# A change to a kernel

A Trainium2 kernel in raw Bass. Each change is traced through the code before it is run; then its result is given, and at the end why.

## The inputs

From the reference program:

~~~python
kernel_name = 'mk_adj_preln_d4_adj_r2_9f3f6d'
~~~

The reference program's inputs, by name, type and shape:

~~~text
x: float32 [8, 1024, 64]
adj: float32 [1024, 1024]
L0_gnn_H: float32 [1024, 64]
L0_gnn_W: float32 [64, 64]
L0_gnn_W_ind: float32 [64, 64]
L0_gnn_a_node: float32 [64]
L0_gnn_a_gn: float32 [64]
L0_gnn_a_ge: float32 [64]
L0_gnn_fcW: float32 [64, 128]
L0_gnn_fcb: float32 [128]
L0_gnn_av: float32 [128]
L1_gnn_W: float32 [64, 64]
L1_gnn_a: float32 [128]
L2_gnn_net_params: float32 [8192]
L3_gnn_Wh: float32 [8, 64, 128]
L3_gnn_bh: float32 [8, 128]
L3_gnn_W_out: float32 [1024, 64]
L3_gnn_b_out: float32 [64]
~~~

## The kernel

This version passes the check below. Parts that the changes do not touch are left out, as marked.

~~~python
from contextlib import ExitStack, contextmanager
import concourse.bass as bass
from concourse import mybir
ALU = mybir.AluOpType
ACT = mybir.ActivationFunctionType
F32 = mybir.dt.float32
F32R = mybir.dt.float32r
BF16 = mybir.dt.bfloat16
AX = mybir.AxisListType.X
P = 128
# ... lines 11 to 16 stand in the diff
EPS = 1.0e-5
ZERO_COL = -2.0 ** 100
class Chain:
    def __init__(self, eng, sem, base=0):
        self.eng, self.sem, self.base, self.n = eng, sem, base, 0
    def __call__(self, ins):
        self.n += 1
        ins.then_inc(self.sem, 1)
        self.eng.wait_ge(self.sem, self.base + self.n)
@contextmanager
def fresh_semaphores(nc):
    before = nc.snapshot_sems()
    yield
    nc.clear_and_free_semaphores(nc.allocated_since(before))
    nc.all_engine_barrier()
class Mem:
    pass
def layer_norm(nc, m, name, g):
    with ExitStack() as ctx:
        rows = B * NT
        mean = ctx.enter_context(nc.sbuf_tensor(name + "_mean", [P, rows], F32))
        var = ctx.enter_context(nc.sbuf_tensor(name + "_var", [P, rows], F32))
        sq = ctx.enter_context(nc.sbuf_tensor(name + "_sq", [P, rows, F], F32))
        step = nc.alloc_semaphore(name + "_step")
        centred = nc.alloc_semaphore(name + "_centred")
        squared = nc.alloc_semaphore(name + "_squared")
        var_ready = nc.alloc_semaphore(name + "_var_ready")
        std_ready = nc.alloc_semaphore(name + "_std_ready")
        x = m.x[:].rearrange("p t b f -> p (t b) f")
        h = m.h[:].rearrange("p t b f -> p (t b) f")
        parts = 4
        rp = rows // parts
        cleared = nc.alloc_semaphore(name + "_cleared")
        loaded = nc.alloc_semaphore(name + "_loaded")
        block = ctx.enter_context(nc.Block())
        @block.gpsimd
        def _(pool):
            for w in g.clear:
                pool.memset(w[:], 0.0).then_inc(cleared, 1)
        @block.sync
        def _(sp):
            sp.wait_ge(cleared, len(g.clear))
            for place, src in g.loads:
                sp.dma_start(place, src).then_inc(loaded, 16)
            sp.wait_ge(loaded, 16 * len(g.loads))
        @block.vector
        def _(dve):
            link = Chain(dve, step)
            for q in range(parts):
                r = slice(q * rp, (q + 1) * rp)
                link(dve.tensor_reduce(mean[:, r], x[:, r, :], AX, ALU.add))
                link(dve.tensor_scalar(mean[:, r], mean[:, r], 1.0 / F, None, ALU.mult))
                dve.tensor_tensor(h[:, r, :], x[:, r, :],
                                  mean[:, r].unsqueeze(2).to_broadcast([P, rp, F]),
                                  ALU.subtract).then_inc(centred, 1)
            for q in range(parts):
                r = slice(q * rp, (q + 1) * rp)
                dve.wait_ge(squared, q + 1)
                ins = dve.tensor_reduce(var[:, r], sq[:, r, :], AX, ALU.add)
                link(ins)
            dve.tensor_scalar(var[:], var[:], 1.0 / F, EPS, ALU.mult, ALU.add).then_inc(var_ready, 1)
            dve.wait_ge(std_ready, 1)
            link(dve.reciprocal(var[:], var[:]))
            dve.wait_ge(centred, parts)
            dve.scalar_tensor_tensor(out=h, in0=h, scalar=0.0,
                                     in1=var[:].unsqueeze(2).to_broadcast([P, rows, F]),
                                     op0=ALU.max, op1=ALU.mult)
        @block.scalar
        def _(act):
            for q in range(parts):
                r = slice(q * rp, (q + 1) * rp)
                act.wait_ge(centred, q + 1)
                act.activation(sq[:, r, :], h[:, r, :], ACT.Square).then_inc(squared, 1)
            act.wait_ge(var_ready, 1)
            act.activation(var[:], var[:], ACT.Sqrt).then_inc(std_ready, 1)
def split(nc, ctx, name, shape):
    return (ctx.enter_context(nc.sbuf_tensor(name + "_hi", shape, F32R)),
            ctx.enter_context(nc.sbuf_tensor(name + "_lo", shape, F32R)))
def empty_rows(nc, m):
    with ExitStack() as ctx:
# ... lines 97 to 110 left out
        def _(dve):
# ... lines 112 to 118 left out
            dve.tensor_scalar(sign[:], top[:], 0.0, -1.0, ALU.is_gt, ALU.mult).then_inc(found, 1)
            dve.wait_ge(found, 2)
            dve.wait_ge(counted, 1)
            dve.scalar_tensor_tensor(out=m.row_scale[:], in0=m.ps_score[:, 0, 0:NT * B]
                                     .rearrange("p (t b) -> p t b", b=B), scalar=0.0,
                                     in1=sign[:], op0=ALU.is_gt, op1=ALU.mult)
            dve.wait_ge(turned, 1)
            dve.tensor_scalar(m.marks[:], m.ps_score[:, 1, :], ZERO_COL, None, ALU.mult)
# ... lines 127 to 139 left out
def last_attention(nc, m, w, d, x_saved):
# ... lines 141 to 144 left out
    Q = 32
    NB = N // Q
    RING = 4
    with ExitStack() as ctx:
        def sb(n, shape, dt=F32):
            return ctx.enter_context(nc.sbuf_tensor(f"{name}_{n}", shape, dt))
# ... lines 151 to 155 left out
        x_rep = sb("x_rep", [P, 2, NB, F])
# ... lines 157 to 161 left out
        row_inv = sb("row_inv", [P, 2, NT])
# ... lines 163 to 165 left out
        share = sb("share", [P, HALF])
# ... lines 167 to 176 left out
        fold = sb("fold", [P, F])
# ... lines 178 to 206 left out
        z_ready = sem("z_ready")
# ... lines 208 to 234 left out
        def wide(lo):
            return m.ps_low[:, lo:lo + 2, :].rearrange("p a n -> p (a n)")
# ... lines 237 to 248 left out
        def _(sp):
# ... lines 250 to 262 left out
            def load_bias():
                sp.dma_start(out_bias[:], d["L3_gnn_b_out"].rearrange("(a f) -> a f", a=1).to_broadcast([P, F]))\
# ... lines 265 to 268 left out
            def spread_flags(b):
# ... lines 270 to 272 left out
                sp.dma_start(col_wide[:].rearrange("p i t -> p (i t)"),
                             col_rows[b].rearrange("(a p) t -> a (p t)", a=1).to_broadcast([P, N]))\
# ... lines 275 to 288 left out
            def load_marks(b):
                sp.dma_start(m.marks[:], mark_rows[b].rearrange("(a n) -> a n", a=1).to_broadcast([P, N]))\
# ... lines 291 to 299 left out
            for g in range(UNITS + 2):
                if g < HEAD_UNITS:
                    sp.wait_ge(inv_ready, g + 1)
                    sp.dma_start(inv_rows[g % 2], row_inv[:, g % 2, :]).then_inc(inv_stored, 16)
# ... lines 304 to 306 left out
                    sp.dma_start(inv_cols[:].rearrange("p i t -> p (i t)"),
                                 inv_rows[g % 2].rearrange("(a p) t -> a (p t)", a=1).to_broadcast([P, N]))\
# ... lines 309 to 337 left out
        def _(pe):
            def turn_rows(n, part, bank):
                for k in range(4):
                    t = 4 * part + k
                    for c in range(2):
                        ins = pe.matmul(m.ps_low[c * F:(c + 1) * F, bank, k * P:(k + 1) * P],
                                        m.h[:, t, n, :], m.ident[:], start=True, stop=True)
                return ins
            def rows_of_out(b):
                pe.wait_ge(out_added, (HEADS - 1) * (b + 1))
                for t in range(NT):
                    c, k = t // 2, t % 2
                    ins = pe.matmul(m.ps_low[k * F:(k + 1) * F, 1, c * P:(c + 1) * P], m.h[:, t, b, :],
                                    m.ident[:], start=True, stop=True)
                ins.then_inc(rows_turned, 1)
            def project(g):
# ... lines 354 to 359 left out
                for half in range(2):
                    for k in range(2):
                        ins = pe.matmul(m.ps_low[:, y_banks(g) + half, :], gram[k][:, g % HEADS, :],
                                        xs[:, g // HEADS % 2, half * HALF:(half + 1) * HALF],
                                        start=(k == 0), stop=(k == 1))
                ins.then_inc(y_ready, 1)
            def score(i):
# ... lines 367 to 373 left out
                for half in range(2):
                    for k in range(2):
                        ins = pe.matmul(m.ps_score[:, i % 2, half * HALF:(half + 1) * HALF],
                                        xs[:, batch_of(g) % 2, t * P:(t + 1) * P],
                                        y[g % 2][k][:, half * HALF:(half + 1) * HALF],
                                        start=(k == 0), stop=(k == 1))
                ins.then_inc(scores_ready, 1)
            def values(g, part):
                if part == 0:
                    if g >= HEAD_UNITS:
                        pe.wait_ge(out_rows_loaded, 16 * P // Q * (g - HEAD_UNITS + 1))
                    elif g % HEADS == 0:
                        pe.wait_ge(rows_loaded, 16 * P // Q * (g // HEADS + 1))
                    pe.wait_ge(tile_turned, (g + 1) * NT)
                    if g:
                        pe.wait_ge(hidden_read, g)
                    if g + 2 < UNITS:
                        pe.wait_ge(y_copied, g + 3)
                for b in range(part * NB // 4, (part + 1) * NB // 4):
                    c = b % 2
                    for a in range(P // Q):
                        ins = pe.matmul(m.ps_low[c * F:(c + 1) * F, a, 0:NT * Q],
                                        x_rep[a * Q:(a + 1) * Q, batch_of(g) % 2, b, :],
                                        weights_t[a * Q:(a + 1) * Q, g % 2, b, :, :],
                                        start=(b == c), stop=(b == NB - 2 + c))
                if part == 3:
                    ins.then_inc(values_ready, 1)
            def head_out(g):
# ... lines 402 to 404 left out
                for half in range(2):
                    ins = pe.matmul(m.ps_low[:, half, :], wz[:, g % HEADS, :],
                                    z[:, half * HALF:(half + 1) * HALF], start=True, stop=True)
                ins.then_inc(hidden_ready, 1)
            def final_rows(g):
                pe.wait_ge(z_ready, g + 1)
                pe.wait_ge(out_taken, HEAD_UNITS)
                for t in range(NT):
                    ins = pe.matmul(m.ps_low[:, 0, t * F:(t + 1) * F], z[:, t * P:(t + 1) * P], fold[:],
                                    start=True, stop=True)
                ins.then_inc(hidden_ready, 1)
            def project_out(g):
                pe.wait_ge(hidden_done, g + 1)
                pe.wait_ge(z_ready, g + 2)
                for half in range(2):
                    ins = pe.matmul(m.ps_low[half * F:(half + 1) * F, 0, :], wo[:, g % HEADS, :],
                                    hidden[:, half * HALF:(half + 1) * HALF],
# ... lines 422 to 427 left out
            for h in range(HEADS):
# ... lines 429 to 431 left out
                pe.matmul(m.ps_low[:, h % 2, 0:P], w2, w2, start=True, stop=True).then_inc(gram_ready, 1)
# ... lines 433 to 437 left out
            for g in range(UNITS + 2):
                n, u = g // HEADS + 1, g % HEADS
                for t in range(NT):
# ... lines 441 to 451 left out
                    if 2 <= t < 6 and 1 <= g <= UNITS:
                        values(g - 1, t - 2)
                    if t == 6 and n < B and u in (3, 4):
                        pe.wait_ge(z_ready, g)
                        turn_rows(n, u - 3, prep_bank(n, u - 3)).then_inc(x_turned, 1)
                    if t == 6 and turn_back(g) is not None:
                        pe.wait_ge(z_ready, g)
# ... lines 459 to 461 left out
                    if t == 7 and g + 2 < UNITS:
                        if g:
                            pe.wait_ge(z_ready, g)
# ... lines 465 to 468 left out
        def _(dve):
            def split_rows(n, part):
                dve.wait_ge(x_hi_ready, 2 * n + part + 1)
                cols = slice(part * HALF, (part + 1) * HALF)
                dve.tensor_tensor(xs[F:P, n % 2, cols], m.ps_low[F:P, prep_bank(n, part), :],
# ... lines 474 to 478 left out
            def build_mask(i):
# ... lines 480 to 484 left out
                dve.tensor_tensor(masks[:, t % 4:t % 4 + 2, :], m.mask[:, t:t + 2, :],
                                  col_mask[:, b % 2, :].unsqueeze(1).to_broadcast([P, 2, N]), ALU.min)\
# ... lines 487 to 508 left out
            def leaky(g):
                dve.wait_ge(hidden_read, g + 1)
                dve.scalar_tensor_tensor(out=hidden[:], in0=hidden[:], scalar=0.01, in1=hidden[:],
                                         op0=ALU.mult, op1=ALU.max).then_inc(hidden_done, 1)
            def invert(g):
# ... lines 514 to 517 left out
                dve.reciprocal(row_inv[:, g % 2, :], row_sum[:, g % 2, :]).then_inc(inv_ready, 1)
                if g >= HEAD_UNITS:
                    dve.wait_ge(inv_ready, g + 1)
                    dve.tensor_scalar(inv_high[:, g % 2, :], row_inv[:, g % 2, :], 0.99, None, ALU.mult)\
                       .then_inc(scales_ready, 1)
                    dve.tensor_scalar(inv_low[:, g % 2, :], row_inv[:, g % 2, :], 0.01, None, ALU.mult)\
# ... lines 524 to 526 left out
            for h in range(HEADS):
                dve.wait_ge(gram_hi, h + 1)
                dve.tensor_tensor(gram[1][:, h, :], m.ps_low[:, h % 2, 0:P], gram[0][:, h, :],
# ... lines 530 to 552 left out
        def _(act):
            def round_rows(n, part):
                act.wait_ge(x_turned, 2 * n + part + 1)
                act.copy(xs[:, n % 2, part * HALF:(part + 1) * HALF],
                         m.ps_low[:, prep_bank(n, part), :]).then_inc(x_hi_ready, 1)
            def round_y(g):
# ... lines 559 to 562 left out
                if g >= HEAD_UNITS:
                    act.copy(xs[0:F, g % 2, :], m.ps_low[0:F, 2:4, :].rearrange("p a n -> p (a n)"))
# ... lines 565 to 577 left out
            def copy_z(g):
# ... lines 579 to 581 left out
                act.copy(z[:].rearrange("p (t a j) -> p a t j", t=NT, a=P // Q),
                         m.ps_low[:, :, 0:NT * Q].rearrange("p a (t j) -> p a t j", j=Q)).then_inc(z_ready, 1)
# ... lines 584 to 589 left out
            def final_activate(g):
# ... lines 591 to 597 left out
                for t in range(NT):
                    cols = slice(t * F, (t + 1) * F)
                    act.activation(hidden[:, cols], m.ps_low[:, 0, cols], ACT.Relu,
                                   scale=inv_high[:, g % 2, t:t + 1])
                    ins = act.activation(share[:, cols], m.ps_low[:, 0, cols], ACT.Identity,
                                         scale=inv_low[:, g % 2, t:t + 1])
                ins.then_inc(hidden_read, 1)
            def take_out(g):
# ... lines 606 to 609 left out
                if g % HEADS == 0:
                    act.copy(m.h[:, :, g // HEADS, :], m.ps_low[:, 0, :].rearrange("p (t f) -> p t f", f=F))\
                        .then_inc(out_taken, 1)
                else:
                    act.copy(share[:], m.ps_low[:, 0, :]).then_inc(out_taken, 1)
# ... lines 615 to 620 left out
            def take_rows(b):
                act.wait_ge(rows_turned, b + 1)
                act.copy(m.h[:, :, b, :].rearrange("p (h c) f -> p h c f", h=2),
                         m.ps_low[:, 1, :].rearrange("p (c h f) -> p h c f", h=2, f=F)).then_inc(rows_back, 1)
            round_rows(0, 0)
            round_rows(0, 1)
            for h in range(HEADS):
                act.wait_ge(gram_ready, h + 1)
                act.copy(gram[0][:, h, :], m.ps_low[:, h % 2, 0:P]).then_inc(gram_hi, 1)
# ... lines 630 to 658 left out
        def _(pool):
# ... lines 660 to 671 left out
            def normalise(g):
                pool.wait_ge(z_ready, g + 1)
                pool.wait_ge(inv_spread, 16 * (g + 1))
                rows = z[:].rearrange("p (t i) -> p t i", t=NT)
                pool.tensor_tensor(rows, rows, inv_cols[:].rearrange("p i t -> p t i"), ALU.mult)\
# ... lines 677 to 687 left out
            def shift_rows(b):
# ... lines 689 to 693 left out
                pool.tensor_tensor(shifted[:], m.h[:, :, b, :], out_bias[:].unsqueeze(1).to_broadcast([P, NT, F]),
                                   ALU.add).then_inc(rows_shifted, 1)
            def find_empty(b):
                pool.wait_ge(flag_step, b + 1)
                pool.tensor_scalar(col_flag[:, b, :], largest[:, b, :], 0.0, NEG, ALU.is_equal, ALU.mult)\
                    .then_inc(flags_ready, 1)
                pool.tensor_scalar(row_flag[:, b, :], largest[:, b, :], 0.0, -1.0, ALU.is_gt, ALU.mult)\
                    .then_inc(flags_ready, 1)
            def add_x(g):
# ... lines 703 to 708 left out
                pool.tensor_tensor(x, x, hidden[:, 0:HALF], ALU.add).then_inc(final_ready, 1)
            pool.tensor_tensor(fold[:], m.ident[:, 0:F], m.ident[:, F:P], ALU.add)
# ... lines 711 to 771 left out
def mix(nc, m, ctx, name, values, finish, act_finish=None):
# ... lines 773 to 777 left out
    with ExitStack() as inner:
# ... lines 779 to 782 left out
        def _(act):
            for t in range(NT):
                act.copy(hi[:, t, :], values(t)).then_inc(rounded, 1)
# ... lines 786 to 798 left out
        def _(dve):
            for t in range(NT):
                dve.wait_ge(rounded, t + 1)
                dve.tensor_tensor(lo[:, t, :], values(t), hi[:, t, :], ALU.subtract).then_inc(parted, 1)
# ... lines 803 to 805 left out
class Weights:
    def __init__(self, nc, ctx, name):
        self.nc, self.ctx, self.name, self.clear, self.loads = nc, ctx, name, [], []
    def buffer(self, n, shape):
        return self.ctx.enter_context(self.nc.sbuf_tensor(f"{self.name}_{n}", shape, F32))
    def load(self, place, src):
        self.loads.append((place, src))
    def blocks(self, n, width, parts):
        w = self.buffer(n, [P, width])
        self.clear.append(w)
        for row, col, src in parts:
            self.load(w[row:row + src.shape[0], col:col + src.shape[1]], src)
        return w
def hypergraph_weights(nc, ctx, d):
    g = Weights(nc, ctx, "hyp")
    g.w = g.blocks("w", 2 * P + 2, [
        (0, 0, d["L0_gnn_W"]), (F, F, d["L0_gnn_W"]),
        (0, P, d["L0_gnn_W_ind"]), (F, P + F, d["L0_gnn_W_ind"])])
    g.fc_w = g.blocks("fc_w", 2 * P, [(0, 0, d["L0_gnn_fcW"]), (F, P, d["L0_gnn_fcW"])])
    g.w_t = g.buffer("w_t", [F, 2, F])
    g.vecs = g.buffer("vecs", [F, 4])
    g.fc_b, g.av = g.buffer("fc_b", [P, 1]), g.buffer("av", [P, 1])
    g.member_rows = g.buffer("member_rows", [P, NT, F])
    g.member_cols = g.buffer("member_cols", [P, N])
    for k in range(2):
        g.load(g.w_t[:, k, :], d["l0_wt"])
        g.load(g.member_cols[k * F:(k + 1) * F, :], d["h_t"])
    g.load(g.vecs[:, 0:3], d["l0_vecs"])
    g.load(g.member_rows[:], d["h_rows"])
    g.load(g.fc_b[:], d["L0_gnn_fcb"].rearrange("(f a) -> f a", a=1))
    g.load(g.av[:], d["L0_gnn_av"].rearrange("(f a) -> f a", a=1))
    return g
def graph_attention_weights(nc, ctx, d):
    g = Weights(nc, ctx, "gat")
    g.w = g.blocks("w", P + 4, [(0, 0, d["l1_wt"]), (F, F, d["l1_wt"])])
    g.w_rows = g.buffer("w_rows", [F, 2, F])
    g.a_cols = g.buffer("a_cols", [F, 2])
    for k in range(2):
        g.load(g.w_rows[:, k, :], d["L1_gnn_W"])
    g.load(g.a_cols[:], d["l1_a"])
    return g
def graph_weights(nc, ctx, d):
    g = Weights(nc, ctx, "gl")
    g.w = [g.blocks(f"w{r}", P, [(0, 0, d["L2_w"][r]), (F, F, d["L2_w"][r])]) for r in range(2)]
    return g
def last_weights(nc, ctx, d):
    g = Weights(nc, ctx, "hid")
    g.weights_t = g.buffer("weights_t", [P, 2, N // 32, NT, 32])
    g.wh_t = g.weights_t[:, 0, 0:4, :, :].rearrange("p a (h k) i -> p (a h) (k i)", k=4)\
        .rearrange("p h (k f) -> p h k f", k=2)
    g.wz = g.buffer("wz", [P, HEADS, HID])
    g.wo = g.buffer("wo", [HID, HEADS, F])
    g.bias = g.buffer("bias", [HID, HEADS])
    for k in range(2):
        g.load(g.wh_t[:, :, k, :], d["wh_t"].rearrange("h d f -> d h f"))
        g.load(g.wz[k * F:(k + 1) * F, :, :], d["L3_gnn_Wh"].rearrange("h f d -> f h d"))
    g.load(g.wo[:], d["L3_gnn_W_out"].rearrange("(h d) f -> d h f", d=HID))
    g.load(g.bias[:], d["bh_t"])
    return g
def graph_layer(nc, m, g):
    with ExitStack() as ctx:
        for r in range(2):
            with ExitStack() as part:
                zw = part.enter_context(nc.sbuf_tensor(f"gl{r}_zw", [P, NT, B, F], F32))
                project(nc, m, part, f"gl{r}_p", g.w[r][:], P, [
                    (0, P, lambda q, t: zw[:, t, 2 * q:2 * q + 2, :].rearrange("p a f -> p (a f)"))])
                def finish(dve, t, ps):
                    h = m.h[:, t, :, :].rearrange("p b f -> p (b f)")
                    x = m.x[:, t, :, :].rearrange("p b f -> p (b f)")
                    if r == 0:
                        return dve.tensor_scalar(h, ps, 0.0, None, ALU.max)
                    return dve.scalar_tensor_tensor(out=x, in0=ps, scalar=0.0, in1=x,
                                                    op0=ALU.max, op1=ALU.add)
                mix(nc, m, part, f"gl{r}_m", lambda t: zw[:, t, :, :].rearrange("p b f -> p (b f)"), finish)
def graph_attention_layer(nc, m, g):
    name = "gat"
    TILES = B * NT
# ... lines 883 to 888 stand in the diff
        def sem(n):
            return nc.alloc_semaphore(f"{name}_{n}")
        w, w_rows, a_cols, width = g.w, g.w_rows, g.a_cols, P + 4
        wh = sb("wh", [P, NT, B, F])
        e12 = sb("e12", [P, NT, B // 2, 4])
        pick = sb("pick", [P, B, P], F32R)
        fold = sb("fold", [P, F])
        e2_flat = sb("e2_flat", [P, N])
        e2_parts = sb("e2_parts", [P, N], F32R)
        with ExitStack() as prep:
            ready = nc.alloc_semaphore("gat_ready")
            block = prep.enter_context(nc.Block())
            @block.gpsimd
            def _(pool):
                pool.memset(e2_flat[:], 0.0)
                pool.tensor_tensor(fold[:], m.ident[:, 0:F], m.ident[:, F:P], ALU.add)
            @block.tensor
            def _(pe):
                rows = w_rows[:].rearrange("o a f -> o (a f)")
                pe.matmul(m.ps_misc[:, 0, 0:2], rows, a_cols[:], start=True, stop=True).then_inc(ready, 1)
            @block.vector
            def _(dve):
                dve.tensor_tensor(pick[:], m.ident[:, 0:B].unsqueeze(2).to_broadcast([P, B, P]),
                                  m.ident[:, F:F + B].unsqueeze(2).to_broadcast([P, B, P]), ALU.add)
                dve.wait_ge(ready, 1)
                for k in range(2):
                    half = slice(k * F, (k + 1) * F)
                    dve.tensor_scalar(w[half, P + k:P + k + 1], m.ps_misc[half, 0, 0:1], 0.8, None, ALU.mult)
                    dve.tensor_scalar(w[half, P + 2 + k:P + 3 + k], m.ps_misc[half, 0, 1:2], 0.2, None,
                                      ALU.mult)
        with ExitStack() as part:
            project(nc, m, part, "gat_p", w[:], width, [
                (0, P, lambda q, t: wh[:, t, 2 * q:2 * q + 2, :].rearrange("p a f -> p (a f)")),
                (P, P + 4, lambda q, t: e12[:, t, q, :])])
        ring = m.h[:].rearrange("p (r t) b f -> p r (t b f)", r=RING)
        weights_t = sb("weights_t", [P, 2, NB, NT, Q])
        x_rep = sb("x_rep", [P, 2, NB, F])
        e2_wide = sb("e2_wide", [P, 2, N])
        e2_cols = sb("e2_cols", [P, B * NT])
        e2_turned = sb("e2_turned", [B * NT, P])
        neg_max = sb("neg_max", [P, 2, NT])
        row_sum = sb("row_sum", [P, 2, NT])
        row_inv = sb("row_inv", [P, 2, NT])
        z = m.marks
        v, v_pos = e2_flat[:, 0:HALF], e2_flat[:, HALF:N]
        v_exp = sb("v_exp", [P, HALF])
        row_space = nc.dram_tensor("gat_row_space", (B, N, F), F32).ap()
        e2_space = nc.dram_tensor("gat_e2_space", (B, N), F32).ap()
        e2_gathered = sem("e2_gathered")
        e2_across = sem("e2_across")
        e2_taken = sem("e2_taken")
        e2_saved = sem("e2_saved")
        e2_loaded = sem("e2_loaded")
        e2_spread = sem("e2_spread")
        e2_hi = sem("e2_hi")
        e2_split = sem("e2_split")
        banks_open = sem("banks_open")
        rows_saved = sem("rows_saved")
        rows_loaded = sem("rows_loaded")
        bent = sem("bent")
        scores_ready = sem("scores_ready")
        masked_ready = sem("masked_ready")
        exp_ready = sem("exp_ready")
        tile_turned = sem("tile_turned")
        values_ready = sem("values_ready")
        z_ready = sem("z_ready")
        inv_ready = sem("inv_ready")
        rows_out = sem("rows_out")
        v_ready = sem("v_ready")
        v_bent = sem("v_bent")
        step = sem("step")
        added = sem("added")
        block = ctx.enter_context(nc.Block())
        @block.sync
        def _(sp):
            def spread_e2(u):
                if u:
                    sp.wait_ge(e2_spread, 16 * u)
                if u >= 2:
                    sp.wait_ge(bent, (u - 1) * NT)
                sp.dma_start(e2_wide[:, u % 2, :],
                             e2_space[u].rearrange("(a n) -> a n", a=1).to_broadcast([P, N])).then_inc(e2_spread, 16)
            def load_rows(u):
                sp.dma_start(row_space[u].rearrange("(t p) f -> p t f", p=P), wh[:, :, u, :])\
                  .then_inc(rows_saved, 16)
                sp.wait_ge(rows_saved, 16 * (u + 1))
                if u:
                    sp.wait_ge(rows_loaded, 16 * P // Q * u)
                if u >= 2:
                    sp.wait_ge(values_ready, u - 1)
                for a in range(P // Q):
                    sp.dma_start(x_rep[a * Q:(a + 1) * Q, u % 2, :, :],
                                 row_space[u].rearrange("(b c) f -> c b f", c=Q)).then_inc(rows_loaded, 16)
            sp.wait_ge(e2_taken, 1)
            sp.dma_start(e2_space.rearrange("b (t p) -> (b t) p", p=P), e2_turned[:]).then_inc(e2_saved, 16)
            sp.wait_ge(e2_saved, 16)
            spread_e2(0)
            for k in range(2):
                sp.dma_start(e2_flat[k * F:k * F + B, :], e2_space).then_inc(e2_loaded, 16)
            spread_e2(1)
            load_rows(0)
            load_rows(1)
            for u in range(2, B):
                spread_e2(u)
                load_rows(u)
        @block.tensor
        def _(pe):
            def add_row(i):
                u = i // NT
                if i == 0:
                    pe.wait_ge(e2_split, 1)
                pe.wait_ge(bent, i + 1)
                for half in range(2):
                    cols = slice(half * HALF, (half + 1) * HALF)
                    ins = pe.matmul(m.ps_score[:, i % 2, cols], pick[:, u, :], e2_parts[:, cols],
                                    start=False, stop=True)
                ins.then_inc(scores_ready, 1)
            def open_banks(i):
                if i >= 2:
                    pe.wait_ge(masked_ready, i - 1)
                for half in range(2):
                    cols = slice(half * HALF, (half + 1) * HALF)
                    ins = pe.matmul(m.ps_score[:, i % 2, cols], pick[:, 0, :], m.adj_t[:, 0, cols],
                                    start=True, stop=False)
                ins.then_inc(banks_open, 1)
            def values(u, part):
# ... lines 1015 to 1036 stand in the diff
              .then_inc(e2_across, 1)
            for i in range(2):
                open_banks(i)
            for i in range(3):
# ... lines 1041 to 1057 stand in the diff
                u, t = i // NT, i % NT
                dve.wait_ge(scores_ready, i + 1)
                if i >= RING:
                    dve.wait_ge(tile_turned, i - RING + 1)
                dve.tensor_tensor_reduce(ring[:, i % RING, :], m.ps_score[:, i % 2, :], m.mask[:, t, :], -1.0,
                                         HUGE, ALU.add, ALU.min,
                                         neg_max[:, u % 2, t:t + 1]).then_inc(masked_ready, 1)
            def turn_tile(i):
                u, t = i // NT, i % NT
                dve.wait_ge(exp_ready, i + 1)
                if t == 0 and u >= 2:
                    dve.wait_ge(values_ready, u - 1)
                dve.transpose(weights_t[:, u % 2, :, t, :],
                              ring[:, i % RING, :].rearrange("p (b j) -> p b j", j=Q)).then_inc(tile_turned, 1)
# ... lines 1072 to 1085 stand in the diff
            dve.tensor_tensor(e2_parts[F:P, :], e2_flat[F:P, :], e2_parts[F:P, :], ALU.subtract)\
               .then_inc(e2_split, 1)
            mask_tile(0)
            mask_tile(1)
            for u in range(B + 2):
                for t in range(NT):
                    i = u * NT + t
                    if 0 < i <= TILES:
# ... lines 1094 to 1100 stand in the diff
        @block.scalar
        def _(act):
            def bend(i):
                u, t = i // NT, i % NT
                if t == 0:
                    act.wait_ge(e2_spread, 16 * (u + 1))
                act.wait_ge(banks_open, i + 1)
                act.activation(m.ps_score[:, i % 2, :], e2_wide[:, u % 2, :], ACT.Relu, scale=4.0,
                               bias=e12[:, t, u // 2, u % 2:u % 2 + 1]).then_inc(bent, 1)
            def exp_tile(i):
                u, t = i // NT, i % NT
                act.wait_ge(masked_ready, i + 1)
                act.activation(ring[:, i % RING, :], ring[:, i % RING, :], ACT.Exp, scale=-1.0,
                               bias=neg_max[:, u % 2, t:t + 1],
                               accum_out=row_sum[:, u % 2, t:t + 1]).then_inc(exp_ready, 1)
# ... lines 1116 to 1122 stand in the diff
                act.wait_ge(v_ready, u + 1)
                if u:
                    act.wait_ge(added, u)
                act.activation(v_exp[:], v, ACT.Exp).then_inc(v_bent, 1)
                act.activation(v_pos, v, ACT.Relu).then_inc(v_bent, 1)
            act.wait_ge(e2_across, 1)
            act.copy(e2_turned[:], m.ps_low[0:B * NT, 0, 0:P]).then_inc(e2_taken, 1)
            bend(0)
            bend(1)
            act.wait_ge(e2_loaded, 32)
            act.copy(e2_parts[:], e2_flat[:]).then_inc(e2_hi, 1)
            bend(2)
            for u in range(B + 2):
                for t in range(NT):
                    i = u * NT + t
                    if i < TILES:
# ... lines 1139 to 1147 stand in the diff
            for u in range(B):
                link = Chain(pool, step, 2 * u)
                x = m.x[:, :, u, :]
                pool.wait_ge(v_bent, 2 * u + 2)
                link(pool.tensor_scalar(v_exp[:], v_exp[:], 1.0, -1.0, ALU.min, ALU.add))
                link(pool.tensor_tensor(v_exp[:], v_exp[:], v_pos, ALU.add))
                pool.tensor_tensor(x, x, v_exp[:].rearrange("p (t f) -> p t f", f=F), ALU.add).then_inc(added, 1)
def hypergraph_layer(nc, m, g):
    name = "hyp"
    EN = F
    with ExitStack() as ctx:
        def sb(n, shape, dt=F32):
            return ctx.enter_context(nc.sbuf_tensor(f"{name}_{n}", shape, dt))
        w, width, w_t, vecs, fc_b, av = g.w, 2 * P + 2, g.w_t, g.vecs, g.fc_b, g.av
        member_rows, member_cols = g.member_rows, g.member_cols
        fc_w = g.fc_w[:].rearrange("p (k f) -> p k f", k=2)
        an_w = sb("an_w", [P, 2, P])
        ones = sb("ones", [P, P])
        members = sb("members", [P, N])
        edge_mask = sb("edge_mask", [P, N])
        node_mask = sb("node_mask", [P, NT, EN])
        linked = sb("linked", [P, NT])
        rank = sb("rank", [P, N])
        slots = sb("slots", [P, 1])
        slots_int = sb("slots_int", [P, 1], mybir.dt.int32)
        edge_rows = sb("edge_rows", [P, B, F])
        picks = sb("picks", [P, B * F + 18], F32R)
        picks_neg = sb("picks_neg", [P, B * F], F32R)
        ident_r = sb("ident_r", [P, P], F32R)
        best = sb("best", [P, NT, B])
        h1 = sb("h1", [P, NT, B, F])
        gate = sb("gate", [P, NT, B])
        coef_sum = sb("coef_sum", [P, NT, B])
        minus_one = sb("minus_one", [P, 1])
        neighbours = sb("neighbours", [P, NT, B, F])
        with ExitStack() as part:
            def psb(n, shape, dt=F32):
                return part.enter_context(nc.sbuf_tensor(f"{name}_{n}", shape, dt))
            def sem(n):
                return nc.alloc_semaphore(f"{name}_{n}")
            counts = psb("counts", [P, NT])
            total = psb("total", [P, N])
            upper = psb("upper", [F, 2, EN])
            folded, step = sem("folded"), sem("stepa")
            counted, filled, ranked, triangle = sem("counted"), sem("filled"), sem("ranked"), sem("triangle")
            block = part.enter_context(nc.Block())
            @block.gpsimd
            def _(pool):
                pool.memset(upper[:], 1.0).then_inc(triangle, 1)
                pool.wait_ge(triangle, 1)
                pool.affine_select(out=upper[:], in_=upper[:], compare_op=ALU.is_gt, fill=0.0, base=0,
                                   pattern=[[0, 2], [1, EN]], channel_multiplier=-1).then_inc(triangle, 1)
            @block.tensor
            def _(pe):
                rows = w_t[:].rearrange("o a f -> o (a f)")
                pe.matmul(m.ps_misc[:, 0, 0:P], rows, vecs[:, 0:1].to_broadcast([F, P]),
                          start=True, stop=True)
                pe.matmul(m.ps_misc[:, 1, 0:1], rows, vecs[:, 1:2], start=True, stop=True)\
                  .then_inc(folded, 1)
                pe.wait_ge(filled, 1)
                for half in range(2):
                    cols = slice(half * HALF, (half + 1) * HALF)
                    ins = pe.matmul(m.ps_score[:, 0, cols], ones[0:EN, :], members[0:EN, cols],
                                    start=True, stop=True)
                ins.then_inc(counted, 1)
                pe.wait_ge(filled, 2)
                pe.wait_ge(triangle, 2)
                for half in range(2):
                    cols = slice(half * HALF, (half + 1) * HALF)
                    ins = pe.matmul(m.ps_score[:, 1, cols], upper[:].rearrange("p a e -> p (a e)"),
                                    rank[0:EN, cols], start=True, stop=True)
                ins.then_inc(ranked, 1)
            @block.vector
            def _(dve):
# ... lines 1222 to 1231 left out
                link(dve.tensor_scalar(edge_mask[:], member_cols[:], 0.0, NEG, ALU.is_le, ALU.mult))
                link(dve.tensor_scalar(node_mask[:], member_rows[:], 0.0, NEG, ALU.is_le, ALU.mult))
# ... lines 1234 to 1239 left out
                link(dve.scalar_tensor_tensor(out=total[:], in0=total[:], scalar=float(EN),
                                              in1=m.ps_score[:, 0, :], op0=ALU.mult, op1=ALU.add))
# ... lines 1242 to 1244 left out
                link(dve.scalar_tensor_tensor(out=rank[:], in0=m.ps_score[:, 1, :], scalar=1.0,
                                              in1=rank[:], op0=ALU.add, op1=ALU.mult))
                dve.tensor_scalar(rank[:], rank[:], -1.0, None, ALU.add)
        with ExitStack() as part:
# ... lines 1249 to 1252 left out
            def psb(n, shape, dt=F32):
                return part.enter_context(nc.sbuf_tensor(f"{name}_{n}", shape, dt))
# ... lines 1255 to 1268 left out
            def _(pe):
                def spread_scores(b):
                    if b >= 2:
                        pe.wait_ge(copied, b - 1)
                    for half in range(2):
                        cols = slice(half * HALF, (half + 1) * HALF)
# ... lines 1275 to 1333 left out
            def _(dve):
                link = Chain(dve, step)
                def mask(b):
                    dve.wait_ge(copied, b + 1)
                    s = score[:, b % 2, :]
                    link(dve.scalar_tensor_tensor(out=s, in0=s, scalar=0.2, in1=s, op0=ALU.mult,
# ... lines 1340 to 1344 left out
                def scale(b):
                    dve.wait_ge(summed, b + 1)
                    dve.tensor_scalar(edge_rows[:, b, :], m.ps_misc[:, b % 2, 0:F],
                                      row_sum[:, b:b + 1], None, ALU.mult).then_inc(scaled, 1)
# ... lines 1349 to 1365 left out
        with ExitStack() as part:
            def psb(n, shape, dt=F32):
                return part.enter_context(nc.sbuf_tensor(f"{name}_{n}", shape, dt))
# ... lines 1369 to 1409 left out
            def _(pe):
# ... lines 1411 to 1414 left out
                for b in range(B):
                    ins = pe.transpose(m.ps_score[0:F, b // 4, HALF + (b % 4) * P:HALF + (b % 4 + 1) * P],
# ... lines 1417 to 1428 left out
                pe.matmul(m.ps_turn[:, 1, :].rearrange("p (b e) -> p b e", b=B), av[:].to_broadcast([P, P]), hidden[:, :, 0:EN],
                          start=True, stop=True).then_inc(scored, 1)
            @block.vector
            def _(dve):
# ... lines 1433 to 1437 left out
                dve.tensor_copy(rows_t[:].rearrange("p (a b) e -> p a (b e)", a=2),
                                m.ps_score[0:F, :, 0:HALF]).then_inc(copied, 1)
                dve.tensor_copy(elus_t[:].rearrange("p (a b) e -> p a (b e)", a=2),
                                m.ps_score[0:F, :, HALF:N]).then_inc(copied, 1)
                dve.wait_ge(scored, 1)
                link(dve.tensor_scalar(pick_all[:, 0:B * F], flat, 1.0, None, ALU.add))
                link(dve.tensor_scalar(neg_all[:], flat, -1.0, None, ALU.mult))
# ... lines 1445 to 1452 left out
                for t in range(NT):
                    ins = dve.tensor_tensor(table[:, t, :, :], edge_scores,
                                            node_mask[:, t, :].unsqueeze(1).to_broadcast([P, B, EN]),
# ... lines 1456 to 1458 left out
        with ExitStack() as part:
            def psb(n, shape, dt=F32):
                return part.enter_context(nc.sbuf_tensor(f"{name}_{n}", shape, dt))
# ... lines 1462 to 1482 left out
            def along(v, t):
                return v[:, t, :].unsqueeze(2).to_broadcast([P, B, F])
            def by_batch(v):
                return v.rearrange("p (b f) -> p b f", b=B)
            def row_banks(t):
                if t % 3 == 2:
                    return m.ps_turn[:, 0, :], m.ps_turn[:, 1, :]
                return m.ps_score[:, t % 3, 0:HALF], m.ps_score[:, t % 3, HALF:N]
# ... lines 1491 to 1531 left out
            def _(pool):
# ... lines 1533 to 1536 left out
                with pool.Fori(0, slot_count(pool)) as k:
# ... lines 1538 to 1541 left out
                    for t in range(NT):
                        pool.wait_ge(share_ready, k * NT + t + 1)
                        s = share[:, t % 4, :]
                        pool.tensor_tensor(by_batch(s), by_batch(s), along(pool_coef, t), ALU.mult)\
# ... lines 1546 to 1550 left out
            def _(dve):
# ... lines 1552 to 1559 left out
                with dve.Fori(0, slot_count(dve)) as k:
# ... lines 1561 to 1565 left out
                    dve.scalar_tensor_tensor(out=coef[:], in0=coef[:], scalar=0.0,
                                             in1=linked[:].unsqueeze(2).to_broadcast([P, NT, B]),
                                             op0=ALU.min, op1=ALU.mult).then_inc(coef_asked, 1)
# ... lines 1569 to 1571 left out
                    def scale_away(t):
# ... lines 1573 to 1575 left out
                        dve.tensor_tensor(by_batch(diff[:, t % 2, :]), by_batch(row_banks(t)[1]),
                                          along(beta, t), ALU.mult).then_inc(diff_ready, 1)
# ... lines 1578 to 1589 left out
                    link(dve.tensor_tensor(coef[:], coef[:], small[:, :, 16:17].to_broadcast([P, NT, B]),
                                           ALU.mult))
# ... lines 1592 to 1604 left out
        with ExitStack() as part:
            def divide(dve, t, ps):
                return dve.tensor_scalar(neighbours[:, t, :, :].rearrange("p b f -> p (b f)"), ps,
                                         m.deg_inv[:, t:t + 1], None, ALU.mult)
# ... lines 1609 to 1611 left out
def mix_pair(nc, m, name, neighbours, coef_sum, fc_w, fc_b, av):
    with ExitStack() as ctx:
        def sb(n, shape, dt=F32):
            return ctx.enter_context(nc.sbuf_tensor(f"{name}_{n}", shape, dt))
# ... lines 1616 to 1628 left out
        def _(pe):
# ... lines 1630 to 1650 left out
            for b in range(B):
                q = b // 2
                for s in range(2):
# ... lines 1654 to 1657 left out
                    for half in range(2):
                        cols = slice(half * HALF, (half + 1) * HALF)
# ... lines 1660 to 1680 left out
        def _(dve):
# ... lines 1682 to 1684 left out
            link(dve.tensor_tensor(h, h, coef_sum[:].unsqueeze(3).to_broadcast([P, NT, B, F]), ALU.mult))
            link(dve.tensor_scalar(h, h, -1.0, None, ALU.add))
            dve.nop().then_inc(ready, 1)
            def copy_turned(q, i):
# ... lines 1689 to 1692 left out
                dve.tensor_copy(turned[:, q % 2, s, half * HALF:(half + 1) * HALF],
# ... lines 1694 to 1715 left out
            link(dve.tensor_tensor(neighbours[:], neighbours[:],
                                   first[:].unsqueeze(3).to_broadcast([P, NT, B, F]), ALU.mult))
# ... lines 1718 to 1734 left out
def prepare_graph(nc, m, adj):
    with ExitStack() as ctx:
# ... lines 1737 to 1756 left out
        def _(dve):
            for t in range(NT):
                dve.tensor_scalar(m.mask[:, t, :], adj[:, t, :], 0.0, NEG, ALU.is_le, ALU.mult)
# ... lines 1760 to 1764 left out
def four_layers(nc, d, stages=None):
    with ExitStack() as ctx:
        m = Mem()
        def sb(n, shape, dt=F32):
            return ctx.enter_context(nc.sbuf_tensor(n, shape, dt))
# ... lines 1770 to 1777 left out
        m.ps_low = ctx.enter_context(nc.psum_tensor("ps_low", [P, 4, HALF], F32))
        m.ps_turn = m.ps_low[:, 0:2, :]
        m.ps_misc = m.ps_low[:, 2:4, :]
# ... lines 1781 to 1803 left out
        if stages is None or 3 in stages:
# ... lines 1805 to 1842 left out
~~~

## The check

Each version is built for the chip and then run in the instruction-level simulator with its race detector on. The run must end, and the outputs must be finite and agree with the reference within bounds. A version can fail by a data race, a semaphore race, a deadlock, NaN or inf, wrong values, a read of memory that it has not written, or a refusal by the build. The simulator fills memory that was never written with NaN and refuses most reads of bytes that still belong to an earlier tile.

## Change 1, to the kernel above

~~~diff
--- before.py
+++ after.py
@@ -11,6 +11,7 @@
 B, N, F = 8, 1024, 64
 NT = N // P
 HALF = N // 2
+QUARTER = N // 4
 HEADS, HID = 8, 128
 NEG = -2.0 ** 53
 HUGE = 3.0e38
@@ -883,6 +884,7 @@
     Q = 32
     NB = N // Q
     RING = 4
+    STRETCH = (0, 5, 10, 15, 20, 26, NB)
     with ExitStack() as ctx:
         def sb(n, shape, dt=F32):
             return ctx.enter_context(nc.sbuf_tensor(f"{name}_{n}", shape, dt))
@@ -1015,22 +1017,24 @@
                 if part == 0:
                     pe.wait_ge(rows_loaded, 16 * P // Q * (u + 1))
                     pe.wait_ge(tile_turned, (u + 1) * NT)
-                    if u:
-                        pe.wait_ge(v_ready, u)
-                for b in range(part * NB // 4, (part + 1) * NB // 4):
+                for b in range(STRETCH[part], STRETCH[part + 1]):
                     c = b % 2
                     for a in range(P // Q):
                         ins = pe.matmul(m.ps_low[c * F:(c + 1) * F, a, 0:NT * Q],
                                         x_rep[a * Q:(a + 1) * Q, u % 2, b, :],
                                         weights_t[a * Q:(a + 1) * Q, u % 2, b, :, :],
                                         start=(b == c), stop=(b == NB - 2 + c))
-                if part == 3:
+                if STRETCH[part + 1] == NB:
                     ins.then_inc(values_ready, 1)
-            def fold_rows(u):
-                pe.wait_ge(z_ready, u + 1)
-                for t in range(NT):
-                    ins = pe.matmul(m.ps_low[:, 0, t * F:(t + 1) * F], z[:, t * P:(t + 1) * P], fold[:],
-                                    start=True, stop=True)
+            def fold_rows(u, a):
+                if a == 0:
+                    pe.wait_ge(z_ready, u + 1)
+                    if u:
+                        pe.wait_ge(v_ready, u)
+                for k in range(4):
+                    t = 4 * a + k
+                    ins = pe.matmul(m.ps_low[:, a, QUARTER + k * F:QUARTER + (k + 1) * F],
+                                    z[:, t * P:(t + 1) * P], fold[:], start=True, stop=True)
                 ins.then_inc(rows_out, 1)
             pe.wait_ge(e2_gathered, 1)
             pe.matmul(m.ps_low[0:B * NT, 0, 0:P], e2_cols[:], m.ident[:], start=True, stop=True)\
@@ -1041,17 +1045,19 @@
                 add_row(i)
                 if i == 0:
                     open_banks(2)
-            for u in range(B + 1):
+            for u in range(B + 2):
                 for t in range(NT):
                     i = u * NT + t
                     if i + 3 < TILES:
                         open_banks(i + 3)
+                    if u >= 2 and t == 0:
+                        fold_rows(u - 2, 0)
+                    if 1 <= u <= B and 1 <= t <= 6:
+                        values(u - 1, t - 1)
                     if i + 3 < TILES:
                         add_row(i + 3)
-                    if u and 2 <= t < 6:
-                        values(u - 1, t - 2)
-                    if u and t == 7:
-                        fold_rows(u - 1)
+                    if u >= 2 and t == 0:
+                        fold_rows(u - 2, 1)
         @block.vector
         def _(dve):
             def mask_tile(i):
@@ -1072,14 +1078,14 @@
             def invert(u):
                 dve.reciprocal(row_inv[:, u % 2, :], row_sum[:, u % 2, :]).then_inc(inv_ready, 1)
             def scale_rows(u):
-                dve.wait_ge(rows_out, u + 1)
+                dve.wait_ge(rows_out, 2 * u + 2)
                 dve.wait_ge(inv_ready, u + 1)
                 if u:
                     dve.wait_ge(v_bent, 2 * u)
-                dve.tensor_tensor(v.rearrange("p (t f) -> p t f", f=F),
-                                  m.ps_low[:, 0, :].rearrange("p (t f) -> p t f", f=F),
-                                  row_inv[:, u % 2, :].unsqueeze(2).to_broadcast([P, NT, F]),
-                                  ALU.mult).then_inc(v_ready, 1)
+                dve.tensor_tensor(v.rearrange("p (a k f) -> p a k f", a=2, f=F),
+                                  m.ps_low[:, 0:2, QUARTER:HALF].rearrange("p a (k f) -> p a k f", f=F),
+                                  row_inv[:, u % 2, :].rearrange("p (a k) -> p a k", a=2).unsqueeze(3)
+                                  .to_broadcast([P, 2, 4, F]), ALU.mult).then_inc(v_ready, 1)
             dve.tensor_copy(e2_cols[:].rearrange("p (q k t) -> p q k t", k=2, t=NT),
                             e12[:, :, :, 2:4].rearrange("p t q k -> p q k t")).then_inc(e2_gathered, 1)
             dve.wait_ge(e2_hi, 1)
@@ -1094,7 +1100,7 @@
                         turn_tile(i - 1)
                     if i + 2 < TILES:
                         mask_tile(i + 2)
-                    if t == 0 and u >= 2:
+                    if t == 2 and u >= 2:
                         scale_rows(u - 2)
                     if t == 1 and 1 <= u <= B:
                         invert(u - 1)
@@ -1116,7 +1122,7 @@
             def copy_z(u):
                 act.wait_ge(values_ready, u + 1)
                 if u:
-                    act.wait_ge(rows_out, u)
+                    act.wait_ge(rows_out, 2 * u)
                 act.copy(z[:].rearrange("p (t a j) -> p a t j", t=NT, a=P // Q),
                          m.ps_low[:, :, 0:NT * Q].rearrange("p a (t j) -> p a t j", j=Q)).then_inc(z_ready, 1)
             def bend_rows(u):
@@ -1139,9 +1145,9 @@
                         exp_tile(i)
                     if i + 3 < TILES:
                         bend(i + 3)
-                    if t == 6 and 1 <= u <= B:
+                    if t == 7 and 1 <= u <= B:
                         copy_z(u - 1)
-                    if t == 1 and u >= 2:
+                    if t == 3 and u >= 2:
                         bend_rows(u - 2)
         @block.gpsimd
         def _(pool):
~~~

### Trace

1. Hunks in order.
- QUARTER = 256 is added.
- STRETCH = (0, 5, 10, 15, 20, 26, 32) is added.
- `values` takes six parts and loses `pe.wait_ge(v_ready, u)`. `fold_rows(u, a)` writes `ps_low[:, a, 256:512]` for a = 0, 1, holds the v_ready wait, and increments rows_out twice per u.
- The PE loop runs to B + 2. Folds move to t = 0 of trip u for unit u-2, and values to t = 1..6.
- `scale_rows` waits rows_out 2u+2 and reads banks 0 and 1, columns 256:512.
- Its call moves from t = 0 to t = 2.
- `copy_z` waits rows_out 2u.
- `copy_z` moves to t = 7, and `bend_rows` to t = 3.

2. Are the parts complete? For t = 1..6 the parts are 0..5, covering b = 0–4, 5–9, 10–14, 15–19, 20–25 and 26–31. Every b in 0..31 appears once. `start=(b == c)` falls in part 0, and the stops at b = 30 and 31 fall in part 5. `STRETCH[part + 1] == NB` holds only for part 5, so values_ready rises once per unit.

3. Can a fold's `start=True` clear the bits of an open accumulation? Bits clear over the whole 2 KiB bank in the written quadrants, as the Trainium skill's PSUM page states. PE order in trip u = 2 is fold(0,0), add_row(19), fold(0,1), then values(1,0) at t = 1. values(0) ended at u = 1, t = 6. No group is open at a fold, and matmuls complete in program order. Each fold matmul is a complete group, so a later fold's clear loses no sum, and values' own starts reset the bits.

4. Do the rows_out counts agree? After the folds of unit u the value is 2u+2, which is what `dve.wait_ge(rows_out, 2 * u + 2)` needs. `copy_z(u)` needs 2u, both folds of u-1, before z is rewritten. First trip: copy_z(0) skips the wait. Last: copy_z(7) needs 14, and fold(6,1) at u = 8, t = 0 supplies it. scale_rows(7) needs 16, supplied at u = 9, t = 0, which the longer PE loop reaches.

5. Is there a cycle of waits? Take u = 2. PE's open_banks(19) needs masked_ready 18, i.e. tile 17, masked in DVE trip i = 15. fold(0,0) needs z_ready 1, from ACT at u = 1, t = 7. That copy needs values_ready 1, from PE u = 1, t = 6. Before it, ACT's bend(18) needs open_banks(18), issued by PE at i = 15.
add_row(19) needs bent 20, from ACT at i = 16, whose bend(19) needs only open_banks(19). scale_rows(0) at DVE i = 18 needs rows_out 2. Before it, mask_tile(20) needs add_row(20), which PE issues at i = 17 after values(1,0). values(1,0) needs tile_turned 16, supplied by turn_tile(15) at DVE i = 16. bend_rows(0) at ACT i = 19 then needs v_ready 1. A middle trip has the same offsets. In the tail (u = 8, 9) the tile operations vanish and only fold, scale and bend remain, so no cycle appears.

6. Are the new operands legal and ordered right? v as `(a k f)` gives t = 4a + k, matching fold's t and row_inv's split. The PSUM read is fp32 with one PSUM input, and fold columns run 256..511 inside one bank. All those bytes are written by the eight fold matmuls before the read. row_inv slot u%2 is written by invert at DVE (u+1, 1), read at (u+2, 2) and rewritten at (u+3, 1), so the moved call reads the right slot.

7. Does copy_z's read clash with values of the next unit? values(1) follows fold(0,0) on PE, which waited `z_ready, u + 1`. copy_z(0) has therefore finished. Likewise fold(u,0) waits v_ready u before overwriting the fold columns that scale_rows(u-1) reads.

8. What did the wait removed from `values` protect? It held values(u) until scale_rows(u-1) had read ps_low. Now values(1) writes `m.ps_low[c * F:(c + 1) * F, a, 0:NT * Q]`, banks 0..3, columns 0:256, across all partitions as c alternates. scale_rows(0) reads `m.ps_low[:, 0:2, QUARTER:HALF]` in banks 0 and 1. The bytes are disjoint but the banks and quadrants are the same. The PSUM page says TensorE writing and VectorE reading one bank × quadrant collide even at disjoint columns, with wrong data read.

9. Does another wait order them? At u = 2, values(1,0) is issued at PE i = 17 before add_row(20). DVE reaches scale_rows(0) after mask_tile(20), which waits scores_ready 21, so part 0 lies before it. values(1,1) comes at PE i = 18, after open_banks(21), which needs masked_ready 20: tile 19, masked at DVE i = 17, ahead of scale_rows(0). DVE's scale_rows(0) itself waits only rows_out 2 and inv_ready 1, and mask_tile(20) ahead of it waits for scores through tile 20, all met before values(1,1).
values(1,2) at i = 19 follows open_banks(22), needing masked_ready 21, tile 20; that mask precedes scale_rows(0) on DVE and says nothing of its completion. Only open_banks(23) at i = 20, needing tile 21, stands behind a DVE instruction issued after the scale. Parts 1 and 2 are therefore unordered against the read. In trip u = 8 no open_banks is left, so values(7) and scale_rows(6) have even less between them. At u = 9 there are no values.

10. Weighing: counts, accumulation bits, shapes and waits hold, and no deadlock is seen. The fault is the bank sharing between `values(u - 1, 1)` and `scale_rows(u - 2)`, present from u = 2 and left open when the v_ready wait moved to fold_rows. Byte values would come out right if only bytes were compared, and that is the remaining chance of a pass. The forecast is a PSUM bank conflict reported as a data race.

Verdict before the run: it fails with a data race (chance of passing: 24 in 100).

### Result

The version failed with a data race.

~~~text
PsumBankConflict: PSUM bank conflict (core 0): DVE READ(ps_low) and the earlier PE WRITE(ps_low) both use PSUM bank 4, partitions 0-31, and nothing orders them: the earlier instruction is PE instruction #1346 and engine DVE is only synchronized with PE instructions through #1339.
Prior Instruction I-2836 :  PE Matmult out=[dt.float32@ps_low_set:[[2048, 64], [1, 256]]] in=[dt.float32@gat_weights_t_set+9728:[[16384, 32], [1, 256]], dt.float32@gat_x_rep_set+2432:[[4096, 32], [1, 64]]] start_tensor_calc=False stop_tensor_calc=False tile_size=(32, 64) tile_position=(0, 0) 
Current Instruction I-4150 : DVE TensorTensor wait:S[gat_inv_ready]>=1 out=[dt.float32@gat_e2_flat_set:[[1024, 128], [1, 512]]] in=[dt.float32@ps_low_set+256:[[2048, 128], [512, 2], [1, 256]], dt.float32@gat_row_inv_set:[[16, 128], [1, 8], [0, 64]]] op=AluOpType.mult  update:S[gat_v_ready]++1
~~~

## Trying a fix

Steps 8 and 9 found it. PE #1346 reads x_rep offset 2432, so it is values(1,1), b = 6, a = 0, still unordered when scale_rows(0), the DVE instruction, reads; DVE is synchronized only through #1339. All values parts need v_ready first, with scale_rows moved ahead of mask_tile(20).

~~~diff
--- before.py
+++ after.py
@@ -1018,4 +1018,6 @@
                     pe.wait_ge(rows_loaded, 16 * P // Q * (u + 1))
                     pe.wait_ge(tile_turned, (u + 1) * NT)
+                    if u:
+                        pe.wait_ge(v_ready, u)
                 for b in range(STRETCH[part], STRETCH[part + 1]):
                     c = b % 2
@@ -1101,5 +1103,5 @@
                     if i + 2 < TILES:
                         mask_tile(i + 2)
-                    if t == 2 and u >= 2:
+                    if t == 1 and u >= 2:
                         scale_rows(u - 2)
                     if t == 1 and 1 <= u <= B:
~~~

Part 0 now holds every values(u) write behind scale_rows(u-1), the tail included. The risk is deadlock: with the scale at t = 2, mask_tile(20) would need add_row(20), which follows values(1,0). At t = 1 the scale needs only mask_tile(19), whose add_row(19) precedes values, and both folds. copy_z is ordered through values_ready, and row_inv slots still alternate. A hidden later fault is the remaining risk. Chance of passing: 92 in 100.

The patched version passed the check.

The pass confirms that the restored wait and the earlier scale close the conflict without deadlock, though no run tested either hunk alone and the patched version was not run on a chip. This cures the fault. It gives up the overlap of `values` with the scale, and leaves the v_ready wait in `fold_rows` redundant. By the code, t = 0 would also do for the scale. The forecast's "needs only" is too narrow: `scale_rows` also waits inv_ready and, from u = 1, v_bent.

## Why change 1 failed

The deciding rule, same bank × quadrant even at disjoint columns, is in the message and in the Trainium skill's PSUM page. The page reports an error status and wrong data on trn2, so a chip would be harmed whenever the two accesses overlap. Before the change, `pe.wait_ge(v_ready, u)` at part 0 of `values` held every part behind the finished read.

The trace in hindsight. Step 5 is wrong where it says that in the tail only fold, scale and bend remain, but at u = 8 `turn_tile(63)`, `invert(7)`, all of `values(7)` and `copy_z(7)` still run, as step 9 itself notes for `values(7)`; the verdict does not rest on it. Step 3's "No group is open at a fold" holds for `ps_low` only: in trip u = 2 `open_banks(19)` has opened its group in `ps_score` before fold(0,0), and `add_row(19)` closes it after. Those are other banks, so the fold's clear does not reach them. Steps 8 and 9 decided the verdict, and the message agrees with step 9's boundary between parts 0 and 1. It also settles the doubt in step 10, since the check counts banks rather than bytes. Step 9's further pairs, part 2 and `values(7)` with `scale_rows(6)`, follow from the code but the failing run stopped earlier; the wait restored in the patched version covers them too.

To carry over. When a wait is moved away from TensorE writes, check every PSUM bank that they still write against the other engines' reads and writes which the wait let finish first, by bank and quadrant rather than by columns.
